# Tail of the gated FFN: the last down-projection tile computed and added in two column halves, and the final output stores shared between the sync and scalar queues

A Trainium2 kernel in raw Bass, reviewed for correctness before it was run.

## The reference

~~~python
import numpy as np
import jax
import jax.numpy as jnp
def _softmax(x, axis=-1):
    return jax.nn.softmax(x, axis=axis)
def _gelu(x):
    return jax.nn.gelu(x, approximate=True)
def _silu(x):
    return jax.nn.silu(x)
def _sigmoid(x):
    return jax.nn.sigmoid(x)
def _layernorm(x, axis=-1, eps=1e-05):
    m = jnp.mean(x, axis=axis, keepdims=True)
    v = jnp.var(x, axis=axis, keepdims=True)
    return (x - m) / jnp.sqrt(v + eps)
def _scatter_add(tgt, idx, src, axis=0):
    return tgt.at[idx].add(src)
def _segment_sum(src, seg, n):
    return jax.ops.segment_sum(src, seg, n)
kernel_name = 'mk_flamingo_gated_d1_seqx_r8_9073a9'
def setup_inputs(seed: int=0):
    np.random.seed(seed)
    _w = jnp.asarray
    def _rec_inputs():
        import jax
        import jax.numpy as jnp
        _rk = jax.random.key(seed)
        x = 7.22e-05 + 1 * jax.random.normal(jax.random.fold_in(_rk, 1), (32, 64, 512), jnp.float32)
        _lenS = 64 - jax.random.randint(jax.random.fold_in(_rk, 7), (32,), 0, max(1, 64 // 4) + 1, jnp.int32)
        _lenS2 = 64 - jax.random.randint(jax.random.fold_in(_rk, 8), (32,), 0, max(1, 64 // 4) + 1, jnp.int32)
        _ctx_4096P = jax.random.normal(jax.random.fold_in(_rk, 11), (32, 16, 512), jnp.float32)
        _ctx_4096c = jax.random.dirichlet(jax.random.fold_in(_rk, 511), 0.3 * jnp.ones((16,), jnp.float32), (32, 64))
        _ctx_4096t = jnp.einsum('bsk,bkd->bsd', _ctx_4096c, _ctx_4096P)
        _ctx_4096t = _ctx_4096t * jax.lax.rsqrt(jnp.mean(jnp.square(_ctx_4096t)) + 1e-12) * 0.953939
        ctx_4096 = 4.13588e-05 + 0.999923 * (_ctx_4096t + 0.3 * jax.random.normal(jax.random.fold_in(_rk, 611), (32, 64, 512), jnp.float32))
        _g = jax.random.normal(jax.random.fold_in(_rk, 9001), (2, 1), jnp.float32)
        _g = jnp.sign(_g) * jnp.maximum(jnp.abs(_g), 1.0) + (_g == 0) * 1.0
        g_xattn = _g[0]
        g_ffn = _g[1]
        return (x, ctx_4096, g_xattn, g_ffn)
    x, ctx_4096, g_xattn, g_ffn = _rec_inputs()
    def _L0_xattn_setup():
        import jax, jax.numpy as jnp
        import numpy as np
        B, S, D = (1, 256, 512)
        H, HKV, DK, DV = (32, 8, 128, 128)
        key = jax.random.key(seed)
        ks = jax.random.split(key, 7)
        std = 0.02
        return {'q': jax.random.normal(ks[0], (B, S, D), jnp.float32), 'k': jax.random.normal(ks[1], (B, S, D), jnp.float32), 'v': jax.random.normal(ks[2], (B, S, D), jnp.float32), 'Wq': jax.random.normal(ks[3], (H * DK, D), jnp.float32) * std, 'Wk': jax.random.normal(ks[4], (HKV * DK, D), jnp.float32) * std, 'Wv': jax.random.normal(ks[5], (HKV * DV, D), jnp.float32) * std, 'Wd': jax.random.normal(ks[6], (D, H * DV), jnp.float32) * std}
    _L0_xattn_all = _L0_xattn_setup()
    _L0_xattn_in = {k: v for k, v in _L0_xattn_all.items() if k in ('Wq', 'Wk', 'Wv', 'Wd')}
    del _L0_xattn_all
    def _L0_ffn_setup():
        import jax, jax.numpy as jnp
        import numpy as np
        B, S, H, I, R = (4, 32, 512, 1792, 4)
        def _anemll_linear(x, w, su, sv):
            w_eff = w * (su @ sv)
            return jnp.einsum('bsh,oh->bso', x, w_eff)
        key = jax.random.key(seed)
        ks = jax.random.split(key, 10)
        sd = 0.02
        return {'x': jax.random.normal(ks[0], (B, S, H), dtype=jnp.float32), 'gate_w': jax.random.normal(ks[1], (I, H), dtype=jnp.float32) * sd, 'gate_su': jax.random.normal(ks[2], (I, R), dtype=jnp.float32) * 0.5, 'gate_sv': jax.random.normal(ks[3], (R, H), dtype=jnp.float32) * 0.5, 'up_w': jax.random.normal(ks[4], (I, H), dtype=jnp.float32) * sd, 'up_su': jax.random.normal(ks[5], (I, R), dtype=jnp.float32) * 0.5, 'up_sv': jax.random.normal(ks[6], (R, H), dtype=jnp.float32) * 0.5, 'down_w': jax.random.normal(ks[7], (H, I), dtype=jnp.float32) * sd, 'down_su': jax.random.normal(ks[8], (H, R), dtype=jnp.float32) * 0.5, 'down_sv': jax.random.normal(ks[9], (R, I), dtype=jnp.float32) * 0.5}
    _L0_ffn_all = _L0_ffn_setup()
    _L0_ffn_in = {k: v for k, v in _L0_ffn_all.items() if k in ('gate_w', 'gate_su', 'gate_sv', 'up_w', 'up_su', 'up_sv', 'down_w', 'down_su', 'down_sv')}
    del _L0_ffn_all
    return {'x': x, 'ctx_4096': ctx_4096, 'g_xattn': g_xattn, 'g_ffn': g_ffn, 'L0_xattn_Wq': _L0_xattn_in['Wq'], 'L0_xattn_Wk': _L0_xattn_in['Wk'], 'L0_xattn_Wv': _L0_xattn_in['Wv'], 'L0_xattn_Wd': _L0_xattn_in['Wd'], 'L0_ffn_gate_w': _L0_ffn_in['gate_w'], 'L0_ffn_gate_su': _L0_ffn_in['gate_su'], 'L0_ffn_gate_sv': _L0_ffn_in['gate_sv'], 'L0_ffn_up_w': _L0_ffn_in['up_w'], 'L0_ffn_up_su': _L0_ffn_in['up_su'], 'L0_ffn_up_sv': _L0_ffn_in['up_sv'], 'L0_ffn_down_w': _L0_ffn_in['down_w'], 'L0_ffn_down_su': _L0_ffn_in['down_su'], 'L0_ffn_down_sv': _L0_ffn_in['down_sv']}
def reference(x, ctx_4096, g_xattn, g_ffn, L0_xattn_Wq, L0_xattn_Wk, L0_xattn_Wv, L0_xattn_Wd, L0_ffn_gate_w, L0_ffn_gate_su, L0_ffn_gate_sv, L0_ffn_up_w, L0_ffn_up_su, L0_ffn_up_sv, L0_ffn_down_w, L0_ffn_down_su, L0_ffn_down_sv):
    import jax
    import jax.numpy as jnp
    def _L0_xattn_ref(q, k, v, Wq, Wk, Wv, Wd):
        import jax, jax.numpy as jnp
        import numpy as np
        B, S, D = (1, 256, 512)
        H, HKV, DK, DV = (32, 8, 128, 128)
        b, s, _ = q.shape
        exp = H // HKV
        Q = (q @ Wq.T).reshape(b, s, HKV, exp, DK)
        K = (k @ Wk.T).reshape(b, s, HKV, DK)
        V = (v @ Wv.T).reshape(b, s, HKV, DV)
        scale = DK ** (-0.5)
        scores = jnp.einsum('bqhed,bkhd->bheqk', Q, K) * scale
        causal = jnp.tril(jnp.ones((s, s), dtype=bool))
        scores = jnp.where(causal, scores, jnp.finfo(scores.dtype).min)
        probs = jax.nn.softmax(scores, axis=-1)
        attn = jnp.einsum('bheqk,bkhd->bqhed', probs, V)
        attn = attn.reshape(b, s, H * DV)
        return attn @ Wd.T
    def _L0_ffn_ref(x, gate_w, gate_su, gate_sv, up_w, up_su, up_sv, down_w, down_su, down_sv):
        import jax, jax.numpy as jnp
        import numpy as np
        B, S, H, I, R = (4, 32, 512, 1792, 4)
        def _anemll_linear(x, w, su, sv):
            w_eff = w * (su @ sv)
            return jnp.einsum('bsh,oh->bso', x, w_eff)
        a = _anemll_linear(x, gate_w, gate_su, gate_sv)
        b = _anemll_linear(x, up_w, up_su, up_sv)
        d = jax.nn.silu(a) * b
        return _anemll_linear(d, down_w, down_su, down_sv)
    x = x + jnp.tanh(g_xattn[0]) * _L0_xattn_ref(_layernorm(x, axis=-1), ctx_4096, ctx_4096, L0_xattn_Wq, L0_xattn_Wk, L0_xattn_Wv, L0_xattn_Wd)
    x = x + jnp.tanh(g_ffn[0]) * _L0_ffn_ref(_layernorm(x, axis=-1), L0_ffn_gate_w, L0_ffn_gate_su, L0_ffn_gate_sv, L0_ffn_up_w, L0_ffn_up_su, L0_ffn_up_sv, L0_ffn_down_w, L0_ffn_down_su, L0_ffn_down_sv)
    return x
_drawn_inputs = setup_inputs
def setup_inputs(seed=0):
    import zlib
    import numpy as np
    out = dict(_drawn_inputs(seed))
    spreads = {}
    factors = {}
    for name, (base, spread) in spreads.items():
        noise = np.random.default_rng([zlib.crc32(name.encode()), seed]).standard_normal(out[name].shape)
        drawn = base * np.exp(spread * noise) if base else spread * noise
        out[name] = jnp.asarray(drawn.astype(out[name].dtype))
    for name, factor in factors.items():
        out[name] = (out[name] * factor).astype(out[name].dtype)
    return out
~~~

## The kernel before

This version passed the check below.

Parts that the change does not touch are left out, as marked.

~~~python
from contextlib import ExitStack
import concourse.bass as bass
from concourse import mybir
F32 = mybir.dt.float32
F32R = mybir.dt.float32r
ALU = mybir.AluOpType
ACT = mybir.ActivationFunctionType
AX = mybir.AxisListType
P = 128
B, S, D = 32, 64, 512
T = B * S
TT = T // P
KC = D // P
HKV, G, DK = 8, 4, 128
C = 256
NCH = T // C
CB = C // S
CT = C // P
NU = HKV * NCH
HS = S // 2
NR = 2 * G
LR = S + HS
I = 1792
NJ = I // P
NP = 3 * NJ
R = 4
NTB = D // HS
SCALE = float(DK) ** -0.5
MASKED = -3.0e38
EPS = 1e-5
NB = 2
BT = T // (2 * NB)
NHP = HKV * G // 2
NV, NK = NCH, HKV // 2
Q0 = NV + NK
NQ = Q0 + NB * NHP
NW = NQ - NV
NF = NB * NJ
# ... lines 39 to 41 left out
def flamingo(nc, es, x, ctx_t, g_xattn, g_ffn, w1, wq, wd, wf, sf_l, sf_r, out):
# ... lines 43 to 45 left out
    def sem(name):
        return es.enter_context(nc.semaphore(name))
# ... lines 48 to 51 left out
    kd = nc.dram_tensor("k_scratch", [HKV, NCH, P, C], F32).ap()
    vd = nc.dram_tensor("v_scratch", [HKV, NCH, P, CT, DK], F32).ap()
    qd = nc.dram_tensor("q_scratch", [HKV, NCH, P, 2, CB, 2, S], F32).ap()
    ed = nc.dram_tensor("ffn_eff_scratch", [NP, P, D], F32).ap()
    td = nc.dram_tensor("x2_scratch", [TT // 2, 2, NTB, HS, NTB // 4, HS], F32).ap()
    ident = at(0, "ident", [P, P])
    mask4 = at(0.5, "mask4", [P, 4, HS])
    mask = at(1.75, "mask", [P, HS])
    tg = at(1.25, "tg", [P, 2])
    graw = at(1.28125, "graw", [P, 2])
    neg_half = at(1.3125, "neg_half", [P, 2])
# ... lines 63 to 109 left out
    X = at(23, "X", [P, TT, D])
# ... lines 111 to 130 left out
    dn_raw = at(197, "dn_raw", [P, D])
    dn_hi = [at(199, "dn_hi0", [P, D], F32R), at(79, "dn_hi1", [P, D], F32R)]
    dn_lo = [at(201, "dn_lo0", [P, D], F32R), at(81, "dn_lo1", [P, D], F32R)]
    d_hi = [at(kib, f"d_hi{n}", [P, 2, BT], F32R) for n, kib in enumerate((3, 168, 135))]
    d_lo = [at(kib, f"d_lo{n}", [P, 2, BT], F32R) for n, kib in enumerate((7, 73, 139))]
    f1 = at(11, "f1", [P, BT])
    f5 = at(13, "f5", [P, BT])
    ft1 = at(15, "ft1", [P, BT])
    ft2 = at(17, "ft2", [P, BT])
    banks = es.enter_context(nc.psum_tensor("bank", [P, 8, 512], F32))
    bank = [banks[:, i, :] for i in range(8)]
    W1_PARTS = [(0, 1), (1, 2)] + [(n, n + 2) for n in range(2, HKV + 2 * KC, 2)]
    d_w1 = [sem(f"d_w1_{n}") for n in range(len(W1_PARTS))]
    d_c0, d_c1, d_g, d_x = sem("d_c0"), sem("d_c1"), sem("d_g"), sem("d_x")
    d_c = [sem(f"d_cb{n}") for n in range(2)]
    g_nm, a_xn, v_nm = sem("g_nm"), sem("a_xn"), sem("v_nm")
    d_ko = [sem(f"d_ko{n}") for n in range(4)]
    d_vo = [sem(f"d_vo{n}") for n in range(2)]
    d_wq = [sem(f"d_wq{n}") for n in range(2)]
    d_qo = [sem(f"d_qo{n}") for n in range(2)]
    d_kq = [sem(f"d_kq{n}") for n in range(2)]
    d_e, d_eo, d_lr = sem("d_e"), sem("d_eo"), sem("d_lr")
    d_X, d_wd, d_out = sem("d_X"), sem("d_wd"), sem("d_out")
    d_q = [sem(f"d_q{n}") for n in range(2)]
    d_k = [sem(f"d_k{n}") for n in range(2)]
    d_v = [sem(f"d_v{n}") for n in range(2)]
    d_f, d_dn = sem("d_f"), sem("d_dn")
    g_const, g_pow, c_split, v_c0 = sem("g_const"), sem("g_pow"), sem("c_split"), sem("v_c0")
    v_c1 = sem("v_c1")
    g_t, g_s, g_wa, g_wd, g_xn = sem("g_t"), sem("g_s"), sem("g_wa"), sem("g_wd"), sem("g_xn")
    g_t2, g_fs, g_fw, g_dn, g_c22 = sem("g_t2"), sem("g_fs"), sem("g_fw"), sem("g_dn"), sem("g_c22")
    g_ct, g_cl, a_ch, v_ws, a_wvh, v_wvl = (sem("g_ct"), sem("g_cl"), sem("a_ch"), sem("v_ws"), sem("a_wvh"),
                                            sem("v_wvl"))
    p_k, p_xt, p_e = sem("p_k"), sem("p_xt"), sem("p_e")
    p_p = {n: sem(f"p_p{n}") for n in range(1, 8)}
    p_st, p_o, p_y = sem("p_st"), sem("p_o"), sem("p_y")
    p_f = {n: sem(f"p_f{n}") for n in range(1, 8)}
    p_yf = sem("p_yf")
    v_xt2, d_xt2, d_xb2 = sem("v_xt2"), sem("d_xt2"), sem("d_xb2")
    a_c0, a_chi, a_k, a_w1, a_tanh = sem("a_c0"), sem("a_chi"), sem("a_k"), sem("a_w1"), sem("a_tanh")
    a_xn2 = sem("a_xn2")
    a_xt, a_xhi, a_wa, a_s1, a_s5, a_c11 = (sem("a_xt"), sem("a_xhi"), sem("a_wa"), sem("a_s1"), sem("a_s5"),
                                            sem("a_c11"))
    a_lr, a_wd, a_exp, a_o = sem("a_lr"), sem("a_wd"), sem("a_exp"), sem("a_o")
    a_x2hi, a_fw, a_dn, a_f1, a_f5, a_silu, a_d = (sem("a_x2hi"), sem("a_fw"), sem("a_dn"), sem("a_f1"),
                                                   sem("a_f5"), sem("a_silu"), sem("a_d"))
    v_const, v_wk, v_ident = sem("v_const"), sem("v_wk"), sem("v_ident")
    v_bn, v_ln, v_eps, v_xn, v_xlo = sem("v_bn"), sem("v_ln"), sem("v_eps"), sem("v_xn"), sem("v_xlo")
    v_t1, v_t2, v_c22, v_c21, v_c12 = sem("v_t1"), sem("v_t2"), sem("v_c22"), sem("v_c21"), sem("v_c12")
    v_lr, v_e = sem("v_lr"), sem("v_e")
    v_turn, v_max, v_sum, v_inv, v_pt = sem("v_turn"), sem("v_max"), sem("v_sum"), sem("v_inv"), sem("v_pt")
    g_mask, g_sub, g_p = sem("g_mask"), sem("g_sub"), sem("g_p")
    v_o, v_y, v_x2s, v_x2lo = sem("v_o"), sem("v_y"), sem("v_x2s"), sem("v_x2lo")
    a_yf, g_yf = sem("a_yf"), sem("g_yf")
    v_f1, v_f2, v_f21, v_f12, v_m, v_d, v_yf = (sem("v_f1"), sem("v_f2"), sem("v_f21"), sem("v_f12"), sem("v_m"),
                                                sem("v_d"), sem("v_yf"))
    LOADS = [0, 1, 2, 3, *range(1, NCH)]
    E_GAP = (NV - 1, NV)
    E_AT = {q: m for m, q in enumerate(q for q in range(NQ) if q not in E_GAP)}
    E_MOVE = E_AT[NV + 1]
    STATS = {q: m for m, q in enumerate((0, 3, 5, 7, 11, 15, 19, 23))}
    APPLY, COLUMNS, X_SPLIT = ({q + n: m for q, m in STATS.items()} for n in range(1, 4))
    WD_FIRST = range(NQ - 8, NQ - 4)
    WV_ORDER = (0, 4, 3, 2, 1, 5, 6)
    def c_load(j):
# ... lines 196 to 202 left out
    V_BUFFER = (0, 1, 0, 1, 0, 0, 0, 0)
# ... lines 204 to 222 left out
    NWD = NU // 4
# ... lines 224 to 229 left out
    NPAIR = NU // 2
# ... lines 231 to 240 left out
        return 4 * (n // 3) + (0, 2, 3)[n % 3]
    def score_bank(u):
        return 5 if u in (1, 3) else u - 2 if u in (4, 5) else 6 + u % 2
    def prob_of(p):
        return prob[p % 2 if p >= 2 else 2 + p]
    def pt_of(p):
        return pt[p % 2 if p >= 2 else 2 + p]
    def key_block(u, half, b):
        at = b * S + half * HS if second(u)[1] < NCH // 2 else half * P + b * HS
        return k_sb[u % 2][:, at:at + HS]
    def value_bank(u):
        return 4 if u < 2 or u >= NU - 2 else 2
    def value_columns(u):
        return slice(u % 2 * G * S, (u % 2 + 1) * G * S)
    WD_LATE = {2 * k: (k, (0, 1)) for k in range(2, NWD)}
    WD_EARLY = {2 * k + 1: (k, (0, 1, 2, 3) if k == 1 else (2, 3)) for k in range(1, NWD)}
    ROWS1 = {18 + 3 * m: m for m in range(4)}
    TURN1, SUMS1, SPLIT1 = ({p + n: m for p, m in ROWS1.items()} for n in range(1, 4))
    ROWS2 = {0: 4, 3: 5, 6: 6, 9: 7}
    TURN2, SUMS2 = ({n + k: m for n, m in ROWS2.items()} for k in range(2, 4))
    F_FIRST = NPAIR - 2
    def d_buffer(n):
        return 0 if n % 2 == 0 else 1 if n < 13 else 2
    def down_bank(n, k):
        return 4 + k % 4 if n < NF - 1 else (0, 1, 3, 4, 2, 5, 6, 7)[k]
    def ffn_tile(n, k):
        return 2 * (4 * (n // NJ) + k % 4) + k // 4
    block = es.enter_context(nc.Block())
    @block.sync
    def _(sp):
        def load_c(i):
            if 3 <= i < 6:
                sp.wait_ge(a_chi, i - 1)
                sp.wait_ge(c_split, i - 2)
            if i >= 6:
                sp.wait_ge(g_cl, 3 * (i - 4))
            sp.dma_start(c_buffer(i)[:, :, :], ctx_t[LOADS[i]]).then_inc(d_c[i % 2], 16)
        def store_k(c):
            for n in range(4):
                sp.wait_ge(a_k, 4 * c + n + 1)
                sp.dma_start(kd[:, c].rearrange("h p t -> p h t")[:, 2 * n:2 * n + 2, :],
                             k_st[:, 2 * n:2 * n + 2, :]).then_inc(d_ko[n], 16)
        def load_w1(part):
            i, j = W1_PARTS[part]
            to = wk_raw[:, i:j, :] if i < HKV else wv_raw[:, i - HKV:j - HKV, :]
            sp.dma_start(to, w1[i:j].rearrange("n p d -> p n d")).then_inc(d_w1[part], 16)
        def load_x(m):
            if m:
                sp.wait_ge(p_xt, 2 * m)
            sp.dma_start(x_st[:, :, :], x[2 * m:2 * m + 2].rearrange("n p d -> p n d")).then_inc(d_x, 16)
        def load_w(w):
            if w < 2:
                sp.wait_ge(v_wvl, 7)
                sp.wait_ge(d_vo[1], 16 * 2)
            elif w < 4:
# ... lines 296 to 380 left out
        def quad_dmas(q):
# ... lines 382 to 388 left out
            if q + 6 < len(LOADS):
                load_c(q + 6)
            if q in E_AT and m + 1 < NP:
                load_lr(m + 1)
            if q in (NV - 4, NV - 3):
                load_w(q - NV + 4)
            if w == 0:
                load_w(2)
            if 0 <= w and w + 3 < NW:
                load_w(w + 3)
            if q in COLUMNS and COLUMNS[q] < 7:
                load_x(COLUMNS[q] + 1)
        for q in range(NQ):
# ... lines 402 to 453 left out
        for p in range(3, NPAIR):
# ... lines 455 to 459 left out
            if p == 4:
                sp.wait_ge(v_pt, 2)
                sp.wait_ge(p_o, 4)
                load_X(2)
                load_X(3)
            if p % 2 == 1 and p // 2 + 1 < NWD:
                load_wd(p // 2 + 1)
            if p == NPAIR - 4:
                sp.wait_ge(d_eo, 16 * NP)
                for n in range(2):
                    sp.wait_ge(d_qo[n], 16 * NB * NHP // 2)
                load_f(0)
            if p in TURN1:
                turn_columns(TURN1[p])
        load_v(NU - 2)
        load_v(NU - 1)
        sp.wait_ge(v_pt, NPAIR)
        load_down(0)
        for n in range(1, NF):
            load_f(n)
            if n >= 2:
                load_down(n - 1)
            if n - 1 in TURN2:
                turn_columns(TURN2[n - 1])
            if n == NJ + 2:
                sp.wait_ge(v_yf, 8 * NJ)
                sp.dma_start(out[:TT // 2].rearrange("n p d -> p n d"), X[:, :TT // 2, :]).then_inc(d_out, 16)
        load_down(NF - 1)
        for k in range(8):
            sp.wait_ge(v_yf, 8 * (NF - 1) - 3 + k + 1)
            t = ffn_tile(NF - 1, k)
            sp.dma_start(out[t], X[:, t, :]).then_inc(d_out, 16)
        sp.wait_ge(d_out, 16 * 9)
    @block.tensor
    def _(pe):
        def three_pass(to, pairs, start=True, stop=True, onto=False):
            n = 0
            for (ah, al), (bh, bl) in pairs:
                for a, b in ((ah, bh), (ah, bl), (al, bh)):
                    last = pe.matmul(to, a, b, start=(start and n == 0), stop=(stop and n == 3 * len(pairs) - 1),
                                     skip_group_check=onto)
                    n += 1
            return last
        def keys(c):
            p = c % 2
            if c:
                pe.wait_ge(a_chi, c + 1)
                pe.wait_ge(c_split, c)
            for h in range(HKV):
                to = bank[h // 2][:, (h % 2) * C:(h % 2 + 1) * C]
                if c == 0:
                    pe.wait_ge(v_wk, h + 1)
                if h % 2 == 0 and c:
                    pe.wait_ge(a_k, 4 * c + h // 2 - 3)
                pairs = [((wk_hi[:, h, k, :], wk_lo[:, h, k, :]), (c_hi[p][:, k, :], c_lo[p][:, k, :]))
                         for k in range(KC)]
                if c == 0 and h == 0:
                    pe.wait_ge(v_c0, 1)
                    three_pass(to, pairs[:2], stop=False)
                    pe.wait_ge(v_c1, 1)
                    last = three_pass(to, pairs[2:], start=False)
                else:
                    last = three_pass(to, pairs)
                if h % 2:
                    last.then_inc(p_k, 1)
# ... lines 525 to 542 left out
        def product(q, n, to, a, b, onto=False):
# ... lines 544 to 548 left out
            else:
# ... lines 550 to 552 left out
                out = bank[to][:, :].rearrange("p (s t) -> p s t", s=4)
            three_pass(out, pairs, start=not onto, onto=onto).then_inc(p_p[n], 1)
        def quad(q):
            if q == 0:
# ... lines 557 to 595 left out
        def scores(u):
# ... lines 597 to 608 left out
            if u >= 8:
                pe.wait_ge(v_turn, u - 1)
            if u >= 8 and u % 2 == 0:
                pe.wait_ge(v_y, 2 * u - 10)
            columns = bank[score_bank(u)][:, :G * LR].rearrange("p (a e s) -> p a e s", a=2, e=2)
# ... lines 614 to 620 left out
        def weighted_values(u):
# ... lines 622 to 634 left out
            for half in range(2):
                for b in range(CB):
                    rows = slice(b * HS, (b + 1) * HS)
                    to = bank[value_bank(u) + b][:, value_columns(u)].rearrange("p (e s) -> p e s", e=G)
                    last = pe.matmul(to[:, :, half * HS:], v_sb[u % 2][rows, half, :],
# ... lines 640 to 642 left out
        def output(i):
# ... lines 644 to 654 left out
            elif i < 4:
                pe.wait_ge(v_y, i - 1)
            elif i < 2 * NU - 5 and i % 4 == 1:
                pe.wait_ge(v_turn, min((i + 7) // 2, NU - 2) + 1)
            elif i < 2 * NU - 5:
                pe.wait_ge(v_y, output_before(i) + 1)
            three_pass(bank[output_bank(i)][:, :],
                       [((o_hi[ob][:, e, t * P:(t + 1) * P], o_lo[o_buffer(u)][:, e, t * P:(t + 1) * P]),
                         (wd_hi[par][:, e, :], wd_lo[par][:, e, :])) for e in range(G)]).then_inc(p_y, 1)
# ... lines 664 to 695 left out
        def ffn_product(n, number, to, a, b, onto=False):
            blk = n // NJ
            lo = x2_lo_last[:, :, 0] if blk == 1 and b == 6 else x2_lo[blk][:, :, b]
            three_pass(bank[to][:, :].rearrange("p (s t) -> p s t", s=4),
                       [((wf_hi[:, a, k, :], wf_lo[:, a, k, :]), (x2_hi[blk][:, :, b, k, :], lo[:, :, k, :]))
                        for k in range(2)], start=not onto, onto=onto).then_inc(p_f[number], 1)
# ... lines 702 to 726 left out
            ffn_product(n, 2, 0, 1, 1, onto=True)
            pe.wait_ge(v_f1, n + 1)
            ffn_product(n, 7, 1, 5, 5, onto=True)
            pe.wait_ge(a_f5, n + 1)
            ffn_product(n, 3, 2, 6, 2, onto=True)
        def down(n):
            pe.wait_ge(a_dn, n + 1)
            pe.wait_ge(g_dn, n + 1)
            b = d_buffer(n)
            for k in range(8):
                half, cols = k // 4, slice(k % 4 * P, (k % 4 + 1) * P)
                if k % 4 == 0:
                    pe.wait_ge(v_d, 2 * n + half + 1)
                if n == NF - 1:
                    if k == 1:
                        pe.wait_ge(v_f2, NF)
                    elif k == 2:
                        pe.wait_ge(v_f21, NF)
                    elif k == 3:
                        pe.wait_ge(v_yf, 8 * n - 3)
                    elif k >= 5:
                        pe.wait_ge(a_yf, k - 4)
                elif 8 * n + k >= 4:
                    pe.wait_ge(v_yf, 8 * n + k - 3)
                else:
                    pe.wait_ge(v_y, 2 * (NU - 2) + k + 1)
                to = bank[down_bank(n, k)][:, :]
                pe.matmul(to, d_hi[b][:, half, cols], dn_hi[n == NF - 1][:, :], start=True, stop=False)
                pe.matmul(to, d_hi[b][:, half, cols], dn_lo[n == NF - 1][:, :], start=False, stop=False)
                pe.matmul(to, d_lo[b][:, half, cols], dn_hi[n == NF - 1][:, :], start=False, stop=True).then_inc(p_yf, 1)
        gate_up(0)
        for i in range(2 * NU - 4, 2 * NU):
            output(i)
        gate_up(1)
        down(0)
        for n in range(2, NF):
            gate_up(n)
            down(n - 1)
        down(NF - 1)
    @block.scalar
    def _(a):
        def chi(c):
            a.wait_ge(d_c[c % 2], 16 * ((c + 1) // 2))
            if c >= 2:
                a.wait_ge(p_k, 4 * (c - 1))
            a.activation(c_hi[c % 2][:, :, :], c_buffer(c)[:, :, :], ACT.Copy).then_inc(a_chi, 1)
        def wv_hi_of(n):
            k = WV_ORDER[n]
            if k < 3:
                part = {0: 0, 1: 2, 2: 6}[k]
                a.wait_ge(d_w1[5 + part // 2], 16)
                raw = wv_raw[:, part:part + 2, :]
            else:
                a.wait_ge(v_ws, 4)
                raw = wvs[:, k - 3, :, :]
            a.activation(wv_hi[:, k, :, :], raw, ACT.Copy).then_inc(a_wvh, 1)
        def keys_out(c):
            for n in range(4):
# ... lines 785 to 787 left out
                a.activation(k_st[:, 2 * n:2 * n + 2, :], bank[n][:, :].rearrange("p (h t) -> p h t", h=2),
                             ACT.Copy).then_inc(a_k, 1)
                if 1 <= c <= 2 and 4 * (c - 1) + n < 7:
                    wv_hi_of(4 * (c - 1) + n)
        def c_combinations(j):
# ... lines 793 to 854 left out
        def quad(q):
            w = q - NV
            if -1 <= w < NW - 1 and q < NQ - 1:
                left_hi(w + 1)
            a.wait_ge(p_p[1], q + 1)
# ... lines 860 to 919 left out
        def x2_hi_of(m):
# ... lines 921 to 927 left out
            if m == 7:
                a.wait_ge(p_yf, 8 * 12)
            a.activation(x2_hi[blk][:, s].rearrange("p n k t -> p (n k) t"),
                         xb2[:, 1:8, :, :].rearrange("p n k t -> p (n k) t"), ACT.Copy).then_inc(a_x2hi, 1)
# ... lines 932 to 948 left out
        def down_hi(n):
            a.wait_ge(d_dn, 16 * (n + 1))
            if 0 < n < NF - 1:
                a.wait_ge(p_yf, 8 * n)
            a.activation(dn_hi[n == NF - 1][:, :], dn_raw[:, :], ACT.Copy).then_inc(a_dn, 1)
        def d_hi_of(n, half):
            a.wait_ge(v_m, 2 * n + half + 1)
            if n >= 2:
                a.wait_ge(p_yf, 8 * (n - 1))
            if n == 13:
                a.wait_ge(v_x2lo, 12)
            a.activation(d_hi[d_buffer(n)][:, half, :], bank[2 * half][:, :], ACT.Copy).then_inc(a_d, 1)
        def scaled(k):
            n = NF - 2
            a.wait_ge(p_yf, 8 * n + k + 1)
            if k == 5:
                a.wait_ge(v_m, 2 * NF - 1)
            elif k == 6:
                a.wait_ge(v_f12, NF)
            else:
                a.wait_ge(g_c22, NF)
                a.wait_ge(v_f21, NF)
            a.activation((f1, ft1, ft2)[k - 5][:, :], bank[down_bank(n, k)][:, :], ACT.Copy,
                         scale=tg[:, 1:2]).then_inc(a_yf, 1)
        def ffn(n):
            a.wait_ge(p_f[1], n + 1)
# ... lines 975 to 1015 left out
        a.wait_ge(d_g, 32)
        a.activation(tg[:, :], graw[:, :], ACT.Tanh).then_inc(a_tanh, 1)
        keys_out(1)
        chi(3)
# ... lines 1020 to 1029 left out
        out_hi(0)
        out_hi(1)
        exponentials(2)
        for p in range(3, NPAIR):
            u = 2 * p
            out_hi(u - 4)
            if p in WD_EARLY:
                k, heads = WD_EARLY[p]
                for e in heads:
                    output_hi(k, e)
            if p in SPLIT1:
                x2_hi_of(SPLIT1[p])
            out_hi(u - 3)
            if p in TURN1:
                apply2(TURN1[p])
            if p in WD_LATE:
                k, heads = WD_LATE[p]
                for e in heads:
                    output_hi(k, e)
            exponentials(p)
            if p == F_FIRST:
                for part in range(3):
                    gate_up_hi(0, part)
        for u in range(NU - 4, NU):
            out_hi(u)
        for n in range(NF):
            ffn(n)
    @block.vector
    def _(v):
        def c0_lo(half):
            part = slice(2 * half, 2 * half + 2)
            v.wait_ge(a_chi if half else a_c0, 1)
            v.tensor_tensor(c_lo[0][:, part, :], c_first[:, part, :], f32(c_hi[0][:, part, :]),
                            ALU.subtract).then_inc(v_c1 if half else v_c0, 1)
        def wv_sums():
            for part in range(5, 9):
                v.wait_ge(d_w1[part], 16)
            v.wait_ge(a_w1, HKV)
            v.wait_ge(v_wk, HKV)
            a11, a12, a21, a22 = (wv_raw[:, 2 * n:2 * n + 2, :] for n in range(4))
            v.tensor_tensor(wvs[:, 0], a21, a22, ALU.add).then_inc(v_ws, 1)
            v.tensor_tensor(wvs[:, 2], a11, a21, ALU.subtract).then_inc(v_ws, 1)
            v.wait_ge(v_ws, 1)
            v.tensor_tensor(wvs[:, 1], wvs[:, 0], a11, ALU.subtract).then_inc(v_ws, 1)
            v.wait_ge(v_ws, 3)
            v.tensor_tensor(wvs[:, 3], a12, wvs[:, 1], ALU.subtract).then_inc(v_ws, 1)
        def wv_lo_of(n):
            k = WV_ORDER[n]
            raw = wv_raw[:, {0: 0, 1: 2, 2: 6}[k]:{0: 2, 1: 4, 2: 8}[k], :] if k < 3 else wvs[:, k - 3, :, :]
            v.wait_ge(a_wvh, n + 1)
            v.wait_ge(v_ws, 4)
            v.tensor_tensor(wv_lo[:, k, :, :], raw, f32(wv_hi[:, k, :, :]), ALU.subtract).then_inc(v_wvl, 1)
        def ln_bn(rows):
            for p in range(2):
                v.bn_stats(bn[:, p, :], rows(p)).then_inc(v_bn, 1)
        def ln_moments(n):
# ... lines 1086 to 1090 left out
            v.wait_ge(v_ln, 2 * n + 2)
            v.tensor_scalar(veps[:, :], moments[:, :, 1], EPS, None, ALU.add).then_inc(v_eps, 1)
            if n < 12:
                v.tensor_scalar(neg_mean[:, :], moments[:, :, 0], -1.0, None, ALU.mult).then_inc(v_nm, 1)
        def stats1(m):
            v.wait_ge(d_x, 16 * (m + 1))
# ... lines 1097 to 1101 left out
        def lr_lo(m):
            v.wait_ge(a_lr, 2 * (m + 1))
            n = m >= E_MOVE
            for to, raw, part in ((el, el_raw[n], slice(64, 96)), (er, er_raw[n], slice(32, 64))):
                v.tensor_tensor(to[part, :], raw[part, :], f32(to[part, :]), ALU.subtract).then_inc(v_lr, 1)
        def effective(m):
            v.wait_ge(p_e, m + 1)
            v.wait_ge(d_e, 16 * (m + 1))
            if m:
                v.wait_ge(d_eo, 16 * m)
            v.tensor_tensor(e_eff[:, :], bank[7][:, :], e_raw[m >= E_MOVE][:, :], ALU.mult).then_inc(v_e, 1)
        def quad(q):
            w = q - NV
# ... lines 1115 to 1117 left out
            v.wait_ge(a_s1, q + 1)
            v.tensor_tensor(t1[:, :], bank[1][:, :], s1[:, :], ALU.add).then_inc(v_t1, 1)
            if q == 0:
                lr_lo(0)
# ... lines 1122 to 1134 left out
            if q:
                v.wait_ge(v_c21, q)
            v.tensor_tensor(t2[:, :], bank[1][:, :], s1[:, :], ALU.add).then_inc(v_t2, 1)
            if q >= NQ - 2:
                effective(E_AT[q])
# ... lines 1140 to 1147 left out
            if w >= NK + 2:
                v.wait_ge(d_qo[w % 2], 16 * ((w - NK) // 2))
            v.tensor_tensor(result(q, 1, 1), split(q, t2[:, :]), split(q, s5[:, :]), ALU.add).then_inc(v_c22, 1)
            v.wait_ge(p_p[4], q + 1)
            v.tensor_tensor(result(q, 1, 0), split(q, t2[:, :]), split(q, bank[3][:, :]),
                            ALU.subtract).then_inc(v_c21, 1)
            v.wait_ge(p_p[3], q + 1)
            v.tensor_tensor(result(q, 0, 1), split(q, bank[2][:, :]), split(q, t1[:, :]), ALU.add).then_inc(v_c12, 1)
            if q in E_AT and q < NQ - 2:
                effective(E_AT[q])
            if q + 1 in E_AT:
                lr_lo(E_AT[q + 1])
            if q in STATS and q in X_SPLIT:
                stats1(STATS[q])
            if q == NQ - 2:
# ... lines 1163 to 1167 left out
        def maxima(p):
            v.wait_ge(g_mask, p + 1)
            if p:
                v.wait_ge(g_sub, 2 * p)
            for n, keys in enumerate((slice(0, HS), slice(HS, LR))):
                v.tensor_reduce(row_max[:, :, n], prob_of(p)[:, :, keys], AX.X, ALU.max).then_inc(v_max, 1)
        def sums(p):
            v.wait_ge(a_exp, p + 1)
            for n, keys in enumerate((slice(0, HS), slice(HS, LR))):
                v.tensor_reduce(row_sum[:, :, n], prob_of(p)[:, :, keys], AX.X, ALU.add).then_inc(v_sum, 1)
        def inverse(p):
            v.wait_ge(v_sum, 2 * p + 2)
# ... lines 1180 to 1201 left out
        def add_to_x(i):
# ... lines 1203 to 1208 left out
            to = X[:, CT * second(u)[1] + t, :]
            v.scalar_tensor_tensor(to, bank[output_bank(i)][:, :], tg[:, 0:1], to, ALU.mult, ALU.add).then_inc(v_y, 1)
        def stats2(m):
            v.wait_ge(v_y, 2 * last_unit(m) + 2)
# ... lines 1213 to 1245 left out
        def ffn_sums(n):
            v.wait_ge(p_f[6], n + 1)
            v.wait_ge(a_f1, n + 1)
            if n:
                v.wait_ge(v_f12, n)
            v.tensor_tensor(ft1[:, :], bank[1][:, :], f1[:, :], ALU.add).then_inc(v_f1, 1)
        def gated(n):
            v.wait_ge(p_f[7], n + 1)
            if n:
                v.wait_ge(g_c22, n)
            v.tensor_tensor(ft2[:, :], bank[1][:, :], f1[:, :], ALU.add).then_inc(v_f2, 1)
            v.wait_ge(v_f2, n + 1)
            v.tensor_tensor(f1[:, :], ft2[:, :], bank[3][:, :], ALU.subtract).then_inc(v_f21, 1)
            v.wait_ge(v_f21, n + 1)
            v.wait_ge(a_silu, 2 * n + 1)
            v.tensor_tensor(bank[0][:, :], bank[0][:, :], f1[:, :], ALU.mult).then_inc(v_m, 1)
            if n:
                add_ffn(n - 1, (0,))
            v.wait_ge(p_f[3], n + 1)
            v.tensor_tensor(bank[2][:, :], bank[2][:, :], ft1[:, :], ALU.add).then_inc(v_f12, 1)
        def d_lo_of(n, half):
            v.wait_ge(a_d, 2 * n + half + 1)
            if n >= 2:
                v.wait_ge(p_yf, 8 * (n - 1))
            v.tensor_tensor(d_lo[d_buffer(n)][:, half, :], bank[2 * half][:, :], f32(d_hi[d_buffer(n)][:, half, :]),
                            ALU.subtract).then_inc(v_d, 1)
        def gated_second(n):
            v.wait_ge(a_silu, 2 * n + 2)
            v.wait_ge(g_c22, n + 1)
            v.tensor_tensor(bank[2][:, :], bank[2][:, :], f5[:, :], ALU.mult).then_inc(v_m, 1)
        def add_ffn(n, tiles):
            for k in tiles:
                v.wait_ge(p_yf, 8 * n + k + 1)
                if n == NF - 1 and k >= 5:
                    v.wait_ge(g_yf, k - 4)
                to = X[:, ffn_tile(n, k), :]
                v.scalar_tensor_tensor(to, bank[down_bank(n, k)][:, :], tg[:, 1:2], to, ALU.mult, ALU.add).then_inc(v_yf, 1)
        v.wait_ge(g_const, 6)
        v.tensor_copy(ident_r[:, :], ident[:, :]).then_inc(v_ident, 1)
        for n in range(4):
            rows = slice(n * HS, (n + 1) * HS)
            v.tensor_copy(mask[rows, :], mask4[rows, n, :]).then_inc(v_const, 1)
        c0_lo(0)
# ... lines 1289 to 1349 left out
        for n in range(NF):
# ... lines 1351 to 1353 left out
                if n - 1 in ROWS2:
                    stats2(ROWS2[n - 1])
            if n - 1 in ROWS2:
                ln_moments(8 + ROWS2[n - 1])
            if n in TURN2:
                turned2(TURN2[n])
            if n in SUMS2:
                x2_sums(SUMS2[n])
            gated(n)
            if n:
                add_ffn(n - 1, (1, 2, 3))
                d_lo_of(n, 0)
                gated_second(n)
                add_ffn(n - 1, (4,))
                d_lo_of(n, 1)
                if n < NF - 1:
                    add_ffn(n - 1, (5, 6, 7))
            else:
                d_lo_of(0, 0)
                gated_second(0)
                d_lo_of(0, 1)
                for i in range(2 * NU - 4, 2 * NU):
                    add_to_x(i)
            if n in SUMS2:
                x2_lo_of(SUMS2[n])
            if n in ROWS2 and n not in SUMS2:
                stats2(ROWS2[n])
        add_ffn(NF - 1, range(8))
    @block.gpsimd
    def _(g):
        g.memset(ident[:, :], 0.0).then_inc(g_const, 1)
        g.memset(mask4[:, :, :], 0.0).then_inc(g_const, 1)
        g.memset(neg_half[:, :], -0.5).then_inc(g_const, 1)
        g.wait_ge(g_const, 3)
        g.affine_select(out=ident[:, :], in_=ident[:, :], compare_op=ALU.not_equal, fill=1.0, base=0,
                        pattern=[[-1, P]], channel_multiplier=1).then_inc(g_const, 1)
        g.affine_select(out=mask4[:, :, :], in_=mask4[:, :, :], compare_op=ALU.is_ge, fill=MASKED, base=0,
                        pattern=[[-HS, 4], [-1, HS]], channel_multiplier=1).then_inc(g_const, 2)
        def c_lo_of(c):
            g.wait_ge(a_chi, c + 1)
            if c >= 2:
                g.wait_ge(p_k, 4 * (c - 1))
            g.tensor_tensor(c_lo[c % 2][:, :, :], c_buffer(c)[:, :, :], f32(c_hi[c % 2][:, :, :]),
                            ALU.subtract).then_inc(c_split, 1)
        def c_sums(j):
            raw, to = by_block(c_buffer(c_load(j))[:, :, :]), [rows_of(ct[:, n]) for n in range(4)]
            if j == 0:
                g.wait_ge(d_c0, 16)
                g.wait_ge(d_c1, 16)
            else:
                g.wait_ge(d_c[c_load(j) % 2], 16 * ((c_load(j) + 1) // 2))
                g.wait_ge(a_ch, 3 * j)
                g.wait_ge(g_cl, 3 * j)
            b11, b12, b21, b22 = raw[:, :2, 0], raw[:, :2, 1], raw[:, 2:, 0], raw[:, 2:, 1]
            g.tensor_tensor(to[0], b12, b11, ALU.subtract).then_inc(g_ct, 1)
# ... lines 1409 to 1424 left out
        def ln_pow(n):
# ... lines 1426 to 1431 left out
            if n < 12:
                g.wait_ge(g_pow, n + 1)
                g.wait_ge(v_nm, n + 1)
                g.tensor_tensor(shift[:, :], neg_mean[:, :], rstd[:, :], ALU.mult).then_inc(g_nm, 1)
        def x_sums(m):
            g.wait_ge(a_xt, 2 * m + 2)
# ... lines 1438 to 1443 left out
        def left_sums(w):
# ... lines 1445 to 1454 left out
            to = [sums[:, n, :, :].rearrange("p k d -> p (k d)") for n in range(4)]
            g.tensor_tensor(to[0], a21, a22, ALU.add).then_inc(g_s, 1)
            g.tensor_tensor(to[2], a11, a21, ALU.subtract).then_inc(g_s, 1)
            g.wait_ge(g_s, 4 * w + 1)
# ... lines 1459 to 1461 left out
        def left_lo(w):
            p, raw, sums = w % 2, w_raw[w_buffer(w)], ws[w_buffer(w)]
            raws = (raw[:, 0, :], raw[:, 1, D // 2:], sums[:, :, :, :].rearrange("p n k d -> p (n k d)"))
            for n, (part, raw) in enumerate(zip((slice(0, 2), slice(2, 3), slice(3, 7)), raws)):
                g.wait_ge(a_wa, 3 * w + n + 1)
                g.tensor_tensor(wa_lo[p][:, part, :, :].rearrange("p n k d -> p (n k d)"), raw,
# ... lines 1468 to 1473 left out
        def masked(p):
# ... lines 1475 to 1478 left out
            g.tensor_tensor(to, to, mask[:, :].rearrange("p (o j k) -> p o j k", o=1, j=1).broadcast_to([P, NR, 2, HS]),
                            ALU.add).then_inc(g_mask, 1)
        def less_max(p):
            g.wait_ge(v_max, 2 * p + 2)
            for n, keys in enumerate((slice(0, HS), slice(HS, LR))):
                to = prob_of(p)[:, :, keys]
                g.tensor_tensor(to, to, row_max[:, :, n:n + 1].broadcast_to([P, NR, keys.stop - keys.start]),
                                ALU.subtract).then_inc(g_sub, 1)
        def over_sum(p):
            g.wait_ge(v_inv, p + 1)
            for n, keys in enumerate((slice(0, HS), slice(HS, LR))):
                to = prob_of(p)[:, :, keys]
                g.tensor_tensor(to, to, row_inv[:, :, n:n + 1].broadcast_to([P, NR, keys.stop - keys.start]),
                                ALU.mult).then_inc(g_p, 1)
        def apply2(m):
            g.wait_ge(g_pow, 8 + m + 1)
            if m:
                g.wait_ge(v_xt2, m)
            for p in range(2):
                g.tensor_scalar(xn2[:, p, :], X[:, 2 * m + p, :], moments[:, p, 0:1], rstd[:, p:p + 1], ALU.subtract,
                                ALU.mult).then_inc(g_xn, 1)
        def x2_sums(m):
            g.wait_ge(d_xb2, 64 * (m + 1))
# ... lines 1502 to 1507 left out
        def ffn_left_sums(n):
# ... lines 1509 to 1514 left out
            to = [fs[:, k, :, :].rearrange("p k d -> p (k d)") for k in range(4)]
            g.tensor_tensor(to[0], a21, a22, ALU.add).then_inc(g_fs, 1)
            g.tensor_tensor(to[2], a11, a21, ALU.subtract).then_inc(g_fs, 1)
            g.wait_ge(g_fs, 4 * n + 1)
# ... lines 1519 to 1532 left out
        def second_up(n):
            g.wait_ge(v_f2, n + 1)
            g.wait_ge(a_f5, n + 1)
            g.tensor_tensor(f5[:, :], ft2[:, :], f5[:, :], ALU.add).then_inc(g_c22, 1)
        def ffn(n):
            if n + 1 < NF:
# ... lines 1539 to 1554 left out
        def add_scaled(k):
            to = X[:, ffn_tile(NF - 2, k), :]
            g.wait_ge(a_yf, k - 4)
            g.tensor_tensor(to, to, (f1, ft1, ft2)[k - 5][:, :], ALU.add).then_inc(g_yf, 1)
        c_sums(0)
        c_lo_of(1)
# ... lines 1561 to 1623 left out
def kernel(**inputs):
# ... lines 1625 to 1654 left out
    args = [nc.dram_tensor(f"in_{k}", v.shape, F32, kind="ExternalInput").ap() for k, v in arrays.items()]
    out = nc.dram_tensor("out", [TT, P, D], F32, kind="ExternalOutput").ap()
# ... lines 1657 to 1660 left out
~~~

## The change

The change shortens the end of the kernel. The final down-projection tile is computed as two 256-column accumulation groups, so that the Vector engine can add the first half to the residual and its store can start before the second half is ready. The last eight output tiles are stored alternately from the sync and scalar queues, which spreads the issue cost. Two new semaphores, `p_half` and `v_half`, carry the first half's completion.

~~~diff
--- before.py
+++ after.py
@@ -164,9 +164,9 @@
     p_k, p_xt, p_e = sem("p_k"), sem("p_xt"), sem("p_e")
     p_p = {n: sem(f"p_p{n}") for n in range(1, 8)}
     p_st, p_o, p_y = sem("p_st"), sem("p_o"), sem("p_y")
     p_f = {n: sem(f"p_f{n}") for n in range(1, 8)}
-    p_yf = sem("p_yf")
+    p_yf, p_half, v_half = sem("p_yf"), sem("p_half"), sem("v_half")
     v_xt2, d_xt2, d_xb2 = sem("v_xt2"), sem("d_xt2"), sem("d_xb2")
     a_c0, a_chi, a_k, a_w1, a_tanh = sem("a_c0"), sem("a_chi"), sem("a_k"), sem("a_w1"), sem("a_tanh")
     a_xn2 = sem("a_xn2")
     a_xt, a_xhi, a_wa, a_s1, a_s5, a_c11 = (sem("a_xt"), sem("a_xhi"), sem("a_wa"), sem("a_s1"), sem("a_s5"),
@@ -264,8 +264,12 @@
     def down_bank(n, k):
         return 4 + k % 4 if n < NF - 1 else (0, 1, 3, 4, 2, 5, 6, 7)[k]
     def ffn_tile(n, k):
         return 2 * (4 * (n // NJ) + k % 4) + k // 4
+    def store_last(engine, k):
+        t = ffn_tile(NF - 1, k)
+        engine.wait_ge(v_yf, 8 * (NF - 1) - 3 + k + 1)
+        engine.dma_start(out[t], X[:, t, :]).then_inc(d_out, 16)
     block = es.enter_context(nc.Block())
     @block.sync
     def _(sp):
         def load_c(i):
@@ -484,13 +488,14 @@
             if n == NJ + 2:
                 sp.wait_ge(v_yf, 8 * NJ)
                 sp.dma_start(out[:TT // 2].rearrange("n p d -> p n d"), X[:, :TT // 2, :]).then_inc(d_out, 16)
         load_down(NF - 1)
-        for k in range(8):
-            sp.wait_ge(v_yf, 8 * (NF - 1) - 3 + k + 1)
-            t = ffn_tile(NF - 1, k)
-            sp.dma_start(out[t], X[:, t, :]).then_inc(d_out, 16)
-        sp.wait_ge(d_out, 16 * 9)
+        for k in range(0, 8, 2):
+            store_last(sp, k)
+        t = ffn_tile(NF - 1, 7)
+        sp.wait_ge(v_half, 1)
+        sp.dma_start(out[t][:, :D // 2], X[:, t, :D // 2]).then_inc(d_out, 16)
+        sp.wait_ge(d_out, 16 * 10)
     @block.tensor
     def _(pe):
         def three_pass(to, pairs, start=True, stop=True, onto=False):
             n = 0
@@ -750,8 +755,13 @@
                     pe.wait_ge(v_yf, 8 * n + k - 3)
                 else:
                     pe.wait_ge(v_y, 2 * (NU - 2) + k + 1)
                 to = bank[down_bank(n, k)][:, :]
+                if n == NF - 1 and k == 7:
+                    for part, done in ((slice(0, D // 2), p_half), (slice(D // 2, D), p_yf)):
+                        three_pass(to[:, part], [((d_hi[b][:, half, cols], d_lo[b][:, half, cols]),
+                                                  (dn_hi[1][:, part], dn_lo[1][:, part]))]).then_inc(done, 1)
+                    continue
                 pe.matmul(to, d_hi[b][:, half, cols], dn_hi[n == NF - 1][:, :], start=True, stop=False)
                 pe.matmul(to, d_hi[b][:, half, cols], dn_lo[n == NF - 1][:, :], start=False, stop=False)
                 pe.matmul(to, d_lo[b][:, half, cols], dn_hi[n == NF - 1][:, :], start=False, stop=True).then_inc(p_yf, 1)
         gate_up(0)
@@ -1053,8 +1063,13 @@
         for u in range(NU - 4, NU):
             out_hi(u)
         for n in range(NF):
             ffn(n)
+        for k in range(1, 7, 2):
+            store_last(a, k)
+        t = ffn_tile(NF - 1, 7)
+        a.wait_ge(v_yf, 8 * NF - 3)
+        a.dma_start(out[t][:, D // 2:], X[:, t, D // 2:]).then_inc(d_out, 16)
     @block.vector
     def _(v):
         def c0_lo(half):
             part = slice(2 * half, 2 * half + 2)
@@ -1377,9 +1392,15 @@
             if n in SUMS2:
                 x2_lo_of(SUMS2[n])
             if n in ROWS2 and n not in SUMS2:
                 stats2(ROWS2[n])
-        add_ffn(NF - 1, range(8))
+        add_ffn(NF - 1, range(7))
+        t = ffn_tile(NF - 1, 7)
+        v.wait_ge(g_yf, 3)
+        for part, done, added in ((slice(0, D // 2), p_half, v_half), (slice(D // 2, D), p_yf, v_yf)):
+            v.wait_ge(done, 1 if done is p_half else 8 * NF)
+            v.scalar_tensor_tensor(X[:, t, part], bank[down_bank(NF - 1, 7)][:, part], tg[:, 1:2], X[:, t, part],
+                                   ALU.mult, ALU.add).then_inc(added, 1)
     @block.gpsimd
     def _(g):
         g.memset(ident[:, :], 0.0).then_inc(g_const, 1)
         g.memset(mask4[:, :, :], 0.0).then_inc(g_const, 1)
~~~

## The check

The check is the build for the chip, then a run in the instruction-level simulator with its race detector on. The run must end, and the outputs must be finite and agree with the reference within bounds. The ways it can end:

A. it passes
B. a data race: two accesses to the same memory (SBUF, PSUM or DRAM) that nothing orders, a PSUM bank conflict among them
C. a semaphore race: a wait that different increments can meet, or an increment or clear that is not ordered with a wait and can change what the wait sees
D. deadlock or hang: instructions wait on each other for ever, whether the build finds the cycle, the simulator stops, or the run times out
E. NaN or inf turns up in an output or on the way
F. wrong values: finite, but they differ from the reference by more than the check allows
G. a read of memory that was never written or still holds another tile's data, or an access out of bounds
H. the build refuses the kernel: no space, an operand or instruction that the hardware rules do not allow, or a check of the builder such as low-precision accumulation
I. the chip stops the program with an error

## The review, before the run

**Counts on `p_yf`.** The last `down` increments `p_yf` for k = 0..6. At k = 7 the first half increments `p_half` and the second half `p_yf`. The total stays 8·NF, which is what `v.wait_ge(done, 1 if done is p_half else 8 * NF)` expects. No other wait on `p_yf` changes.

**Counts on `v_yf`.** The loop leaves 8·(NF−1)−3, because tiles 5 to 7 of n = NF−2 go through `add_scaled`. `add_ffn(NF - 1, range(7))` brings it to 8·NF−4, and the second half to 8·NF−3. `store_last` for k = 6 waits for 8·NF−4, and the scalar queue's half store for 8·NF−3. Both are exact.

**Counts on `d_out`.** There is one bulk store, four even tiles and one half on sync, then three odd tiles and one half on scalar. That is ten stores, so `sp.wait_ge(d_out, 16 * 10)` needs every increment and is not ambiguous, although two queues feed the semaphore.

**Residual X, tile 7.** GpSimd's `add_scaled(7)` raises `g_yf` to 3, and Vector waits `v.wait_ge(g_yf, 3)` before either half. Each half store waits on the semaphore of its own half. The SBUF columns and DRAM columns of the two stores are disjoint.

**Deadlock.** The scalar stores come after all of `ffn(n)`, so `scaled` has already released `a_yf`. The `pe.wait_ge(a_yf, 3)` for k = 7 still runs before the new branch. No cycle appears.

**Arithmetic.** `three_pass` issues hi·hi, hi·lo and lo·hi, the same three products in the same order as before. The slices are 256 wide in operand and output. `keys` already runs two 256-column groups in one bank.

**Written-bits.** The second group's `start=True` clears the bits of the whole bank, but the first group is finished and its data stays. The values should be right. About 150 semaphores are visible, below the 256 on the core, of which some are reserved.

**PSUM bank 7.** This is the place that deserves the least trust. `down_bank(NF - 1, 7)` is 7, and both halves go to `to = bank[7]`, in columns 0..255 and 256..511. A bank is 512 fp32, so both halves lie in the same 2 KiB bank across all four quadrants.

PE increments `p_half` on the third matmul and goes straight on to three more matmuls into bank 7, with no wait between. Vector, released by `p_half`, runs `scalar_tensor_tensor` with `bank[down_bank(NF - 1, 7)][:, part]`, which reads columns 0..255 of that bank. The only later PE-to-Vector edge is `p_yf` at 8·NF, and Vector waits on it after the first read. Nothing orders that read against the second half's matmul writes.

The columns are disjoint, but the Trainium skill's PSUM page says a TensorE write and a VectorE read of one bank and quadrant collide even on different columns, and that bank is the unit to guard.

The old tail gave each k a different bank, and PE signalled only after the whole bank was written. `keys` likewise increments `p_k` only after the odd head has filled its bank. The new code breaks that pattern.

Vector may be busy with tile 6 while PE finishes tile 7, so the two might not overlap in simulated time. That is luck of timing, not an ordering. A detector that goes by semaphores and treats a bank as the unit reports it. A detector that compares only bytes lets it through, and then the rest looks sound. Putting the second half in another free bank, or signalling only after both halves, would remove the doubt.

Chances: A 0.35, B 0.57, C 0.02, D 0.01, E 0.01, F 0.01, G 0.01, H 0.01, I 0.01.

Forecast: B.

## The result

The version failed with a data race.

~~~text
PsumBankConflict: PSUM bank conflict (core 0): DVE READ(bank) and the earlier PE WRITE(bank) both use PSUM bank 7, partitions 0-31, and nothing orders them: the earlier instruction is PE instruction #6749 and engine DVE is only synchronized with PE instructions through #6746. Two engines may not access one 2048-byte PSUM bank within the same 32-partition quadrant at the same time, reads included and whether or not their bytes overlap (here partitions 0-127 on PE and 0-127 on DVE): the bank is one single-ported RAM per partition and the hardware does not arbitrate. On trn2 the NEFF runs to completion and NRT reports TRAINIUM_NC_ERROR_TYPE_PSUM_COLLISION (NRT_EXEC_COMPLETED_WITH_ERR, code 1004), a colliding read can return corrupted data and a colliding Activation or DVE write is mostly dropped; measured for every pairing of a PE write, an Activation read or write and a DVE read or write in one block, clean across quadrants and across banks. Order the two with a semaphore wait, or put them on different banks. (neuron-cc's scheduler fences such pairs, in a pass concourse does not run; Tile serializes the accesses to each PSUM bank.)
Prior Instruction I-10353 :  PE Matmult out=[dt.float32@bank_set+3840:[[4096, 128], [1, 256]]] in=[dt.float32r@dn_hi1_158_set+256:[[512, 128], [1, 256]], dt.float32r@d_lo2_166_set+896:[[1024, 128], [1, 128]]] start_tensor_calc=False stop_tensor_calc=True tile_size=(128, 128) tile_position=(0, 0)  update:S[p_yf]++1
Current Instruction I-16064 : DVE TensorScalarPtr wait:S[p_half]>=1 out=[dt.float32@X_120_set+7680:[[8192, 128], [1, 256]]] in=[dt.float32@bank_set+3584:[[4096, 128], [1, 256]], dt.float32@tg_52_set+1:[[2, 128], [1, 1]], dt.float32@X_120_set+7680:[[8192, 128], [1, 256]]] op0=AluOpType.mult reverse0=False op1=AluOpType.add reverse1=False apply_transpose=False is_tensor_scalar_addr=False is_scalar_tensor_tensor=True is_tensor_tensor_scan=False negate_second_output=False  update:S[v_half]++1
~~~

## The repair

A later version passed the same check. Against the failing version:

~~~diff
--- before.py
+++ after.py
@@ -751,19 +751,21 @@
                         pe.wait_ge(v_yf, 8 * n - 3)
                     elif k >= 5:
                         pe.wait_ge(a_yf, k - 4)
                 elif 8 * n + k >= 4:
                     pe.wait_ge(v_yf, 8 * n + k - 3)
                 else:
                     pe.wait_ge(v_y, 2 * (NU - 2) + k + 1)
                 to = bank[down_bank(n, k)][:, :]
                 if n == NF - 1 and k == 7:
-                    for part, done in ((slice(0, D // 2), p_half), (slice(D // 2, D), p_yf)):
+                    for part, done, to in ((slice(0, D // 2), p_half, bank[7]), (slice(D // 2, D), p_yf, bank[0])):
+                        if done is p_yf:
+                            pe.wait_ge(v_yf, 8 * n - 3 + 1)
                         three_pass(to[:, part], [((d_hi[b][:, half, cols], d_lo[b][:, half, cols]),
                                                   (dn_hi[1][:, part], dn_lo[1][:, part]))]).then_inc(done, 1)
                     continue
                 pe.matmul(to, d_hi[b][:, half, cols], dn_hi[n == NF - 1][:, :], start=True, stop=False)
                 pe.matmul(to, d_hi[b][:, half, cols], dn_lo[n == NF - 1][:, :], start=False, stop=False)
                 pe.matmul(to, d_lo[b][:, half, cols], dn_hi[n == NF - 1][:, :], start=False, stop=True).then_inc(p_yf, 1)
         gate_up(0)
         for i in range(2 * NU - 4, 2 * NU):
             output(i)
@@ -1390,21 +1392,22 @@
                 for i in range(2 * NU - 4, 2 * NU):
                     add_to_x(i)
             if n in SUMS2:
                 x2_lo_of(SUMS2[n])
             if n in ROWS2 and n not in SUMS2:
                 stats2(ROWS2[n])
         add_ffn(NF - 1, range(7))
         t = ffn_tile(NF - 1, 7)
         v.wait_ge(g_yf, 3)
-        for part, done, added in ((slice(0, D // 2), p_half, v_half), (slice(D // 2, D), p_yf, v_yf)):
+        for part, done, added, last in ((slice(0, D // 2), p_half, v_half, bank[7]),
+                                        (slice(D // 2, D), p_yf, v_yf, bank[0])):
             v.wait_ge(done, 1 if done is p_half else 8 * NF)
-            v.scalar_tensor_tensor(X[:, t, part], bank[down_bank(NF - 1, 7)][:, part], tg[:, 1:2], X[:, t, part],
+            v.scalar_tensor_tensor(X[:, t, part], last[:, part], tg[:, 1:2], X[:, t, part],
                                    ALU.mult, ALU.add).then_inc(added, 1)
     @block.gpsimd
     def _(g):
         g.memset(ident[:, :], 0.0).then_inc(g_const, 1)
         g.memset(mask4[:, :, :], 0.0).then_inc(g_const, 1)
         g.memset(neg_half[:, :], -0.5).then_inc(g_const, 1)
         g.wait_ge(g_const, 3)
         g.affine_select(out=ident[:, :], in_=ident[:, :], compare_op=ALU.not_equal, fill=1.0, base=0,
                         pattern=[[-1, P]], channel_multiplier=1).then_inc(g_const, 1)
~~~

## Which parts matter

Each of these was run through the same check:

- only the part of the repair at lines 760 to 760 (from `for part, done in ((slice(0, D // 2), p_half), (slice(D // 2, D), p_yf`) of the failing version: passed the check
- only the part of the repair at lines 1399 to 1401 (from `for part, done, added in ((slice(0, D // 2), p_half, v_half), (slice(D`) of the failing version: failed with a data race, as before

## Why

**The fault.** In the last `down` (n = NF−1, k = 7) the PE takes one bank, `to = bank[down_bank(n, k)][:, :]`. `down_bank(NF - 1, 7)` is 7. It then runs two groups into it:

`for part, done in ((slice(0, D // 2), p_half), (slice(D // 2, D), p_yf)):`

Columns 0..255 end with an increment of `p_half`, columns 256..511 with one of `p_yf`. Both ranges lie in bank 7, because a bank is 512 fp32 wide. No PE wait stands between the two groups. On the Vector side, `v.wait_ge(done, 1 if done is p_half else 8 * NF)` releases the first read after `p_half` alone, and that read is of bank 7.

**How the message follows.** The tool's offsets name the two instructions.
- PE #6749 writes from 3840 = 7·512 + 256 and updates `p_yf`, so it is the last matmul of the second group.
- The DVE instruction reads from 3584 = 7·512 with `wait:S[p_half]>=1`, and writes X at 7680 = 15·512. That is tile 15, which is `ffn_tile(NF - 1, 7)`.
- DVE is synchronized through #6746. Each group has three matmuls, so #6747 to #6749 are the second group and #6746 closes the first.

The only later edge, `p_yf` at 8·NF, is waited on after this read. The bytes are disjoint, but the message says that the bank is the unit. "Earlier" in the message does not show how the two would overlap in time; it shows only that nothing orders them.

**The repair, by parts.** The PE part alone passed. It sends the second group to `bank[0]`, so nothing is written to bank 7 while Vector may be reading it. Its `pe.wait_ge(v_yf, 8 * n - 3 + 1)` protects bank 0. Tile k = 0 of the same trip was written there, and with NF = 28 the value is 214, the count after Vector has added that tile. This is a real removal of the conflict.

The Vector part alone failed as before. It changes which bank the second read uses, but the PE still writes both halves to bank 7.

**A pass that is not a proof.** The PE part alone still leaves Vector reading `bank[down_bank(NF - 1, 7)][:, part]`, which is bank 7 columns 256..511, while the new result lies in bank 0. By the visible code, bank 7 there still holds the tile from n = NF−2, k = 7, since `4 + k % 4` gives 7. `ffn_tile` gives tile 15 for that trip too. Half of tile 15 would then receive slice NF−2 a second time and miss slice NF−1, unless an omitted line writes bank 7 in between.

That version passed, so the check's bounds seem to admit the error. This is plausible by estimate, not run: weights of 0.02 times a rank-4 factor make one of 14 slices of the FFN a few thousandths, against a residual of order one. By the visible code the Vector part is therefore needed for the right result, although the check does not show it.

**Not settled.** No run shows the size of that error or the check's bounds. No run tries the PE part without its `v_yf` wait. Signalling Vector only after both groups in bank 7 should also order the pair, but it gives up the early start; not run.

## On a chip

It would do harm if the two accesses overlap in time. The Trainium skill's PSUM page says a TensorE write and a VectorE read of one bank and quadrant collide even on disjoint columns, that the run ends with status 1004 and that the read mostly gets wrong data; no run here shows whether they would overlap on a chip.

## The review in hindsight

The review was right, and the deciding step was "Nothing orders that read against the second half's matmul writes." It got there by placing both column halves in bank 7, noting that the PE goes on without a wait after `p_half`, and noting that the `p_yf` edge comes after the first read. The tool message agrees with each of these.

It left 0.35 on a pass, and named a detector that compares only bytes as the way the version could pass. Its first remedy, another free bank for the second half, is what the repair does. The remedy did not spell out two things the visible code settles: bank 0 is free only once `v_yf` shows that tile k = 0 has been added, and the Vector operand must move to the new bank as well.

## What to carry to other kernels

When one PSUM tile is split so that a reader can start early, check whether the pieces share a 2 KiB bank: disjoint columns do not separate a PE write from a Vector read. Put the later piece in another bank, make the PE wait for the other engines' earlier reads and writes of that bank, and move the reader's operand with it. A passing check does not show that the operand moved: here the version with only the writer changed also passed, although by the visible code its reader takes an older result.
